# A change to a kernel

A Trainium2 kernel in raw Bass. Each change is traced through the code before it is run; then its result is given, and at the end why.

## The inputs

From the reference program:

~~~python
kernel_name = 'mk_adaln_d1_jaxref_r8_01c4a1'
_drawn_inputs = setup_inputs
def setup_inputs(seed: int=0):
    np.random.seed(seed)
    _w = jnp.asarray
    def _L0_attn_setup():
        import math
        import jax, jax.numpy as jnp
        import numpy as np
        IN_F, OUT_F, HID = (512, 512, 512)
        WINDOW, STRIPES = (6, 3)
        def make_sparse_mask(n_in=IN_F, n_out=OUT_F, window=WINDOW, stripes=STRIPES):
            m = np.zeros((n_in, n_out), dtype=np.float32)
            stride = int(math.sqrt(n_in))
            for k in range(stripes):
                ps = stride * k
                for i in range(0, n_in, window):
                    m[ps + i:ps + i + window, i:i + window] = 1.0
            mb = m.astype(bool)
            return jnp.asarray((mb | mb.T).astype(np.float32))
        key = jax.random.key(seed)
        k1, k2, k3, k4 = jax.random.split(key, 4)
        scale = 1.0 / math.sqrt(IN_F)
        x = jax.random.normal(k1, (8, 96, IN_F), dtype=jnp.float32)
        w1 = jax.random.normal(k2, (HID, IN_F), dtype=jnp.float32) * scale
        w2 = jax.random.normal(k3, (OUT_F, HID), dtype=jnp.float32) * scale
        b2 = jax.random.normal(k4, (OUT_F,), dtype=jnp.float32) * scale
        return {'x': x, 'w1': w1, 'w2': w2, 'b2': b2, 'sparse_mask': make_sparse_mask()}
    _L0_attn_in = _L0_attn_setup()
    def _L0_ffn_setup():
        import jax, jax.numpy as jnp
        import numpy as np
        NUM_EXPERTS = 32
        D_MODEL = 512
        TOP_K = 2
        key = jax.random.key(seed)
        k1, k2, k3, k4 = jax.random.split(key, 4)
        x = jax.random.normal(k1, (2, 256, D_MODEL), dtype=jnp.float32)
        gate_w = jax.random.normal(k2, (NUM_EXPERTS, D_MODEL), dtype=jnp.float32) * 0.02
        expert_w = jax.random.normal(k3, (NUM_EXPERTS, D_MODEL, D_MODEL), dtype=jnp.float32) * 0.02
        expert_b = jax.random.normal(k4, (NUM_EXPERTS, D_MODEL), dtype=jnp.float32) * 0.02
        return {'x': x, 'gate_w': gate_w, 'expert_w': expert_w, 'expert_b': expert_b}
    _L0_ffn_in = _L0_ffn_setup()
    _L0_c = _w((lambda *s: np.random.randn(*s).astype(np.float32) * 0.05)(4, 512))
    _L0_wmod = _w((lambda *s: np.random.randn(*s).astype(np.float32) * 0.05)(512, 6 * 512) * 512 ** (-0.5))
    _d = {'L0_attn_x': _L0_attn_in['x'], 'L0_attn_w1': _L0_attn_in['w1'], 'L0_attn_w2': _L0_attn_in['w2'], 'L0_attn_b2': _L0_attn_in['b2'], 'L0_attn_sparse_mask': _L0_attn_in['sparse_mask'], 'L0_ffn_gate_w': _L0_ffn_in['gate_w'], 'L0_ffn_expert_w': _L0_ffn_in['expert_w'], 'L0_ffn_expert_b': _L0_ffn_in['expert_b'], 'L0_c': _L0_c, 'L0_wmod': _L0_wmod}
    _x0 = _d['L0_attn_x']
    _d['L0_attn_x'] = jax.random.normal(jax.random.fold_in(jax.random.key(seed), 1), (4, 256, 512), dtype=_x0.dtype)
    del _x0
    return _d
def setup_inputs(seed=0):
    import zlib
    import numpy as np
    out = dict(_drawn_inputs(seed))
    spreads = {}
    factors = {'L0_attn_b2': 6.971, 'L0_ffn_expert_b': 8.0}
    for name, (base, spread) in spreads.items():
        noise = np.random.default_rng([zlib.crc32(name.encode()), seed]).standard_normal(out[name].shape)
        drawn = base * np.exp(spread * noise) if base else spread * noise
        out[name] = jnp.asarray(drawn.astype(out[name].dtype))
    for name, factor in factors.items():
        out[name] = (out[name] * factor).astype(out[name].dtype)
    return out
~~~

## The kernel

This version passes the check below. Parts that the changes do not touch are left out, as marked.

~~~python
from contextlib import ExitStack
import concourse.bass as bass
from concourse import mybir
F32 = mybir.dt.float32
F32R = mybir.dt.float32r
I32 = mybir.dt.int32
U32 = mybir.dt.uint32
ALU = mybir.AluOpType
ACT = mybir.ActivationFunctionType
AX_X = mybir.AxisListType.X
P = 128
D = 512
NC = D // P
T = 1024
NT = T // P
NB = 4
PAIR = NT // NB
E = 32
K = 2
NOV = (K * T - 1) // P
NCOL = 48
RING = 8
UNIT = NC * D
FIRST = 8
SPLIT = 2
GA, SB, CB, GB = range(4)
ROW_SA, COL_SA, ROW_CA, COL_CA = range(4)
ROW = {GA: 4, SB: 5, CB: 6, GB: 7}
M_JOBS = 8
Y_RING = 8
AHEAD = 6
EPS = 1e-5
EMPTY = 4096.0
C_ID, C_TRI, C_ONE, C_IOTA = 0, 128, 256, 384
C_UP, C_INC, C_PID = 512, 512 + E + 1, 512 + 2 * E + 1
C_ALL = C_PID + K * NT
def adaln_moe(nc, x, w1, w2t, b2, maskt, gatet, wexp, bexp, ct, wmod, consts, out):
    ctx = ExitStack()
    with ctx:
        def sb(name, shape, dt=F32):
            return ctx.enter_context(nc.sbuf_tensor(name, shape, dt))
        def psum(name, shape):
            return ctx.enter_context(nc.psum_tensor(name, shape, F32))
        def sem(name):
            return ctx.enter_context(nc.semaphore(name))
        h2_rows = nc.dram_tensor("h2_rows", [T, D], F32).ap()
        y_rows = nc.dram_tensor("y_rows", [K * T, D], F32).ap()
        mod_rows = nc.dram_tensor("mod_rows", [4, NB, D], F32).ap()
        raw = sb("raw", [P, RING, UNIT])
        w_hi = sb("w_hi", [P, 2, NC, D], F32R)
        w_lo = sb("w_lo", [P, 2, NC, D], F32R)
# ... lines 52 to 55 left out
        xs = sb("xs", [P, NT, D])
# ... lines 57 to 59 left out
        bc = sb("bc", [P, 4, NB, D])
        g = sb("g", [P, 4, D])
        cst = sb("cst", [P, C_ALL])
        b2_bc = sb("b2_bc", [P, D])
        gate = sb("gate", [P, NC, E])
        c_raw = sb("c_raw", [P, NC, NB])
# ... lines 66 to 71 left out
        mv2 = sb("mv2", [P, NT, 2])
        rstd2 = sb("rstd2", [P, NT])
# ... lines 74 to 78 left out
        before = sb("before", [P, NT + 1, E])
# ... lines 80 to 85 left out
        over_cmp = sb("over_cmp", [E, 16])
        over_expert = sb("over_expert", [1, 16], I32)
        over_count = sb("over_count", [1, 1], I32)
        gather_at = sb("gather_at", [P, NCOL], U32)
        scatter_at = sb("scatter_at", [P, NCOL], U32)
        over_at = sb("over_at", [P, 2], U32)
        mod_tmp = g[0:NB, 2:4, :]
        row_sa, row_ca = bc[0:NB, GB, 2, :], bc[0:NB, GB, 1, :]
        row_of = [bc[0:NB, n, 3, :] for n in range(4)]
        ring_g = [h[:, c, :].bitcast(F32) for h in (attn_hi, attn_lo) for c in range(NC)]
        over_i = act[0:E, 0, 0:2 * P].bitcast(I32).rearrange("p (a m) -> p a m", a=2)
        over = act[0:E, 0, 2 * P:3 * P]
        place_f = act[:, 0, 3 * P:3 * P + 6 * K * NT].rearrange("p (a k n) -> p a k n", a=6, k=K)
# ... lines 99 to 115 left out
        ps_t = psum("ps_t", [P, 4, 512])
        ps_y = psum("ps_y", [P, 2, 512])
        ps_m = psum("ps_m", [P, 2, 512])
        ident = cst[:, C_ID:C_ID + P]
        tri = cst[:, C_TRI:C_TRI + P]
        ones = cst[:, C_ONE:C_ONE + P]
        iota = cst[:, C_IOTA:C_IOTA + P]
        upper = cst[0:E, C_UP:C_UP + E + 1]
        upper_inc = cst[0:E, C_INC:C_INC + E]
        pair_id = cst[:, C_PID:C_PID + K * NT].rearrange("p (k n) -> p k n", k=K)
        consts_landed = sem("consts_landed")
        params_landed = sem("params_landed")
        raw_landed = [sem(f"raw_landed{s}") for s in range(RING)]
        x_landed = [sem(f"x_landed{s}") for s in range(2)]
        mask_landed = sem("mask_landed")
        h2_written = [sem(f"h2_written{s}") for s in range(2)]
        bexp_landed = sem("bexp_landed")
        silu_done = sem("silu_done")
        hi_ready = sem("hi_ready")
        lo_ready = sem("lo_ready")
        m_done = sem("m_done")
        m_read = sem("m_read")
        gains_ready = sem("gains_ready")
        mod_stored = [sem(f"mod_stored{n}") for n in range(4)]
        mod_landed = [sem(f"mod_landed{n}") for n in range(4)]
        col_ready = sem("col_ready")
        attn_done = sem("attn_done")
# ... lines 143 to 159 left out
        h2_ready = sem("h2_ready")
# ... lines 161 to 175 left out
        place_ready = sem("place_ready")
        row_hot_ready = sem("row_hot_ready")
        col_one_ready = sem("col_one_ready")
# ... lines 179 to 205 left out
        ov_turn = sem("ov_turn")
        ov_done = sem("ov_done")
        rows_complete = sem("rows_complete")
        rows_landed = [sem(f"rows_landed{n}") for n in range(NT)]
        second_ready = sem("second_ready")
        sum_ready = sem("sum_ready")
        out_ready = [sem(f"out_ready_{w}") for w in ("pool", "dve")]
        stored = sem("stored")
        dve_chain = sem("dve_chain")
        pool_chain = sem("pool_chain")
        def unit_source(j):
            if j >= 2:
                return wmod.rearrange("(p c) n -> p c n", c=NC)[:, :, (j - 2) * D:(j - 1) * D]
            return (w1, w2t)[j].rearrange("(p c) n -> p c n", c=NC)
        def slot3(s):
            return raw[:, s, :].rearrange("p (c n) -> p c n", c=NC)
        block = ctx.enter_context(nc.Block())
        @block.sync
        def _(sp):
            sp.dma_start(c_raw[:], ct.rearrange("p (c b) -> p c b", c=NC)).then_inc(consts_landed, 16)
            sp.dma_start(cst[:], consts).then_inc(consts_landed, 16)
            def load_unit(j):
                sp.dma_start(slot3(j), unit_source(j)).then_inc(raw_landed[j], 16)
            load_unit(0)
            load_unit(1)
            sp.dma_start(g[:], maskt.rearrange("p (c n) -> p c n", c=NC)).then_inc(mask_landed, 16)
            x_v = x.rearrange("(n p) d -> p n d", p=P)
            for s in range(2):
                n = slice(s * NT // 2, (s + 1) * NT // 2)
                sp.dma_start(xs[:, n, :], x_v[:, n, :]).then_inc(x_landed[s], 16)
            load_unit(2)
            load_unit(3)
            sp.dma_start(b2_bc[:], b2.rearrange("(a n) -> a n", a=1).broadcast_to([P, D])
# ... lines 239 to 242 left out
            def load_expert(e, u):
                sp.dma_start(raw[:, u, :], wexp[bass.ds(e, 1), :, :].rearrange("a p n -> (a p) n")
                             ).then_inc(raw_landed[u], 16)
            def store_h2(n):
                sp.wait_ge(h2_ready, n + 1)
                sp.dma_start(h2_rows[n * P:(n + 1) * P, :], h2[:, n % 2, :]).then_inc(h2_written[n % 2], 16)
            for u in range(SPLIT):
                sp.wait_ge(lo_ready, 2 * u + 2)
                load_expert(u, u)
            def store_mod(n):
                if n in (GA, GB):
                    sp.wait_ge(gains_ready, 1 + (n == GB))
                else:
                    sp.wait_ge(m_read, ROW[n] + 1)
                sp.dma_start(mod_rows[n], row_of[n]).then_inc(mod_stored[n], 16)
            def broadcast(n):
                sp.wait_ge(mod_stored[n], 16)
                sp.dma_start(bc[:, n, :, :].rearrange("p b d -> p (b d)"),
                             mod_rows[n:n + 1].rearrange("a b d -> a (b d)").broadcast_to([P, NB * D])
                             ).then_inc(mod_landed[n], 16)
            def reload(u, job):
                sp.wait_ge(m_done, job + 1)
                load_expert(u, u)
            reload(2, ROW_SA)
# ... lines 267 to 275 left out
            broadcast(CB)
            for n in range(NT // 2):
                store_h2(n)
            reload(7, ROW[GB])
            for n in range(NT // 2, NT):
                store_h2(n)
            store_mod(GB)
            broadcast(GB)
            with sp.Fori(1, E // RING) as i:
                for u in range(RING):
                    sp.wait_ge(lo_ready, i * (2 * RING) + 2 * (SPLIT + u + 1 - RING))
                    load_expert(i * RING + u, u)
            sp.wait_ge(owner_ready, 2)
            count = sp.value_load(over_count[0:1, 0:1], min_val=0, max_val=NOV)
            sp.wait_ge(lo_ready, 2 * (SPLIT + E))
            with sp.If(count > 0):
                with sp.Fori(0, NOV) as q:
# ... lines 293 to 304 left out
            y_v = y_rows.rearrange("(k n p) d -> n p k d", p=P, k=K)
            for n in range(NT):
                sp.dma_start(raw[:, n, 0:K * D].rearrange("p (k d) -> p k d", k=K), y_v[n]
                             ).then_inc(rows_landed[n], 16)
            out_v = out.rearrange("b (a p) d -> (b a) p d", p=P)
            for n in range(NT):
                sp.wait_ge(out_ready[n % 2], n // 2 + 1)
                sp.dma_start(out_v[n], xs[:, n, :]).then_inc(stored, 16)
            sp.wait_ge(stored, 16 * NT)
        @block.scalar
        def _(a):
            s = nc.scalar
            a.wait_ge(consts_landed, 2 * 16)
            s.activation(c_silu[:], c_raw[:], ACT.Silu).then_inc(silu_done, 1)
            def split_hi(u, slot, h):
                c = slice(2 * h, 2 * h + 2)
                s.copy(w_hi[:, u % 2, c, :], slot3(slot)[:, c, :]).then_inc(hi_ready, 1)
            def read_m(job, dst, src):
                a.wait_ge(m_done, job + 1)
                s.copy(dst, src).then_inc(m_read, 1)
            def read_row(job, dst):
                read_m(job, dst, ps_m[0:NB, job % 2, :])
            def read_col(job, n):
                read_m(job, mod_col[:, n, :, :].rearrange("p c b -> p (c b)"), ps_m[:, job % 2, 0:NC * NB])
            def modulate(n):
                a.wait_ge(t_done, n + 1)
                if n == 0:
                    a.wait_ge(col_ready, 1)
                b = n // PAIR
                nt = norm[:, n % 2, :].rearrange("p (c m) -> p c m", c=NC)
                for c in range(NC):
                    s.activation(nt[:, c, :], ps_t[:, n % 2, c * P:(c + 1) * P], ACT.Identity,
                                 bias=mod_col[:, 0, c, b:b + 1], scale=mod_col[:, 1, c, b:b + 1]
                                 ).then_inc(ht_ready, 1)
                if n >= 2:
                    a.wait_ge(y_done, n - 1)
                a.wait_ge(ht_ready, NC * (n + 1))
                s.copy(ht_hi[:, :, (n % 2) * P:(n % 2 + 1) * P], nt).then_inc(ht_hi_done, 1)
            def gelu(n):
                a.wait_ge(y_read, n + 1)
                s.activation(act[:, n % 2, :], act[:, n % 2, :], ACT.Gelu).then_inc(gelu_done, 1)
            def copy_h2t(n):
                a.wait_ge(t2_done, n + 1)
                if n >= 2:
                    a.wait_ge(logits_done, n - 1)
                s.copy(g[:, n % 2, :], ps_t[:, 2 + n % 2, :]).then_inc(h2t_ready, 1)
            def expert_hi(e0, u, h):
                if isinstance(e0, int) and e0 + u < 2:
                    a.wait_ge(attn_done, NC)
                else:
                    a.wait_ge((half_used, expert_done)[h], e0 + u)
                if h == 0:
                    a.wait_ge(raw_landed[u % RING], e0 * 2 + 16 * (2 + u // RING))
                split_hi(u, u % RING, h)
            for u in range(SPLIT):
                a.wait_ge(raw_landed[u], 16)
                split_hi(u, u, 0)
                split_hi(u, u, 1)
            for c in range(NC):
                a.wait_ge(attn_read, c + 1)
                s.copy(attn_hi[:, c, :], h2[:, c % 2, :]).then_inc(attn_hi_done, 1)
            read_row(ROW_SA, row_sa)
            read_col(COL_SA, 0)
            read_row(ROW_CA, row_ca)
            read_col(COL_CA, 1)
            modulate(0)
            modulate(1)
            read_row(ROW[GA], row_of[GA])
            modulate(2)
            gelu(0)
            read_row(ROW[SB], row_of[SB])
            modulate(3)
            gelu(1)
            read_row(ROW[CB], row_of[CB])
            modulate(4)
            gelu(2)
            modulate(5)
            gelu(3)
            modulate(6)
            gelu(4)
            copy_h2t(0)
            modulate(7)
            gelu(5)
            copy_h2t(1)
            expert_hi(0, 0, 0)
            expert_hi(0, 0, 1)
            gelu(6)
            copy_h2t(2)
            gelu(7)
            copy_h2t(3)
            expert_hi(0, 1, 0)
            expert_hi(0, 1, 1)
            read_row(ROW[GB], row_of[GB])
            copy_h2t(4)
            copy_h2t(5)
            copy_h2t(6)
            copy_h2t(7)
            a.wait_ge(x2_ready, NT)
# ... lines 403 to 405 left out
            for h in range(2):
                a.wait_ge(share_t_done, h + 1)
                s.copy(share_t[:, h * 512:(h + 1) * 512], ps_t[0:E, 2 + h, :]).then_inc(share_t_read, 1)
            def rows_hi(e0, u):
                a.wait_ge(g_used, e0 + u + 1)
                a.wait_ge(expert_done, e0 + u)
                k = u % 2
                s.copy(ht_hi[:, :, k * P:(k + 1) * P], ps_t[:, k, :].rearrange("p (c m) -> p c m", c=NC)
                       ).then_inc(xt_hi_done, 1)
            def rows_out(e0, u):
                a.wait_ge(expert_done, e0 + u + 2)
                a.wait_ge(rows_left, e0 + u + 1)
                s.copy(ring_y[u % Y_RING], ps_m[:, u % 2, :]).then_inc(expert_read, 1)
            def pick_share(i, j):
                a.wait_ge(bias_done, i * PAIR + j + 1)
                s.copy(share_now[:, j, :], share_t[:, bass.ds(i * (PAIR * P) + j * P, P)]
                       ).then_inc(share_picked, 1)
            def step(i, u, last=False):
                rows_hi(i * RING, u + 1)
                more = not (last and u >= RING - 2)
                if more:
                    expert_hi(i * RING, u + 2, 0)
                rows_out(i * RING, u)
                if more:
                    expert_hi(i * RING, u + 2, 1)
                if u % 4 == 1:
                    pick_share(i, u // 4)
            a.wait_ge(share_t_read, 2)
            a.wait_ge(g_used, 1)
            s.copy(ht_hi[:, :, 0:P], ps_t[:, 0, :].rearrange("p (c m) -> p c m", c=NC)
                   ).then_inc(xt_hi_done, 1)
            with a.Fori(0, E // RING - 1) as i:
                for u in range(RING):
                    step(i, u)
# ... lines 440 to 442 left out
            with a.If(count > 0):
                with a.Fori(0, NOV) as q:
                    with a.If(count > q):
                        a.wait_ge(ov_w, 16 * q + 16)
                        s.copy(w_hi[:, 0, :, :], slot3(0)).then_inc(ov_hi, 1)
                        a.wait_ge(ov_t, q + 1)
                        s.copy(ht_hi[:, :, 0:P], ps_t[:, 0, :].rearrange("p (c m) -> p c m", c=NC)
                               ).then_inc(ov_hi, 1)
                        a.wait_ge(ov_y, q + 1)
                        s.copy(act[:, 0, :], ps_m[:, 0, :]).then_inc(ov_out, 1)
                    with a.Else():
                        a.nop()
# ... lines 455 to 463 left out
        def _(v):
            d = nc.vector
            linked = [0]
            def link(ins):
                linked[0] += 1
                ins.then_inc(dve_chain, 1)
                v.wait_ge(dve_chain, linked[0])
            def split_lo(j, slot, need):
                for h in range(2):
                    c = slice(2 * h, 2 * h + 2)
                    v.wait_ge(hi_ready, need + h + 1)
                    d.tensor_tensor(w_lo[:, j % 2, c, :], slot3(slot)[:, c, :],
                                    w_hi[:, j % 2, c, :].bitcast(F32), ALU.subtract).then_inc(lo_ready, 1)
            def expert_lo(e0, u):
                split_lo(u, u % RING, e0 * 2 + 2 * (SPLIT + u))
            def norm_stats(m, n, done):
                link(d.bn_stats(stats[:, n, :], xs[:, n, :]))
                d.bn_aggr(m[:, n, :], stats[:, n, :]).then_inc(done, 1)
            def norm_rows(n):
                if n >= 2:
                    v.wait_ge(ht_lo_done, n - 1)
                d.tensor_scalar(norm[:, n % 2, :], xs[:, n, :], mv[:, n, 0:1], rstd[:, n:n + 1],
                                ALU.subtract, ALU.mult).then_inc(norm_ready, 1)
            def mask_attn(c):
                v.wait_ge(attn_done, c + 1)
                if c >= 2:
                    v.wait_ge(attn_lo_done, c - 1)
                d.tensor_tensor(h2[:, c % 2, :], ps_t[:, c, :], g[:, c, :], ALU.mult).then_inc(attn_read, 1)
            def attn_lo_part(c):
                v.wait_ge(attn_hi_done, c + 1)
                d.tensor_tensor(attn_lo[:, c, :], h2[:, c % 2, :], attn_hi[:, c, :].bitcast(F32),
                                ALU.subtract).then_inc(attn_lo_done, 1)
            def ht_lo_part(n):
                v.wait_ge(ht_hi_done, n + 1)
                m = slice((n % 2) * P, (n % 2 + 1) * P)
                d.tensor_tensor(ht_lo[:, :, m], norm[:, n % 2, :].rearrange("p (c m) -> p c m", c=NC),
                                ht_hi[:, :, m].bitcast(F32), ALU.subtract).then_inc(ht_lo_done, 1)
            def add_b2(n):
                v.wait_ge(y_done, n + 1)
                if n >= 2:
                    v.wait_ge(x2_ready, n - 1)
                d.tensor_tensor(act[:, n % 2, :], ps_y[:, n % 2, :], b2_bc[:], ALU.add).then_inc(y_read, 1)
            def bound_gain(n, turn):
                v.wait_ge(m_read, ROW[n] + 1)
                row = row_of[n]
                link(d.tensor_scalar(mod_tmp[:, 0, :], row, 0.0, 2.0, ALU.is_ge, ALU.mult))
                link(d.tensor_scalar(mod_tmp[:, 0, :], mod_tmp[:, 0, :], -1.0, None, ALU.add))
                link(d.scalar_tensor_tensor(out=mod_tmp[:, 1, :], in0=row, scalar=-1.0, in1=row,
                                            op0=ALU.mult, op1=ALU.max))
                d.scalar_tensor_tensor(out=row, in0=mod_tmp[:, 1, :], scalar=0.25, in1=mod_tmp[:, 0, :],
                                       op0=ALU.max, op1=ALU.mult).then_inc(gains_ready, 1)
                v.wait_ge(gains_ready, turn + 1)
            def second_stats(n):
                v.wait_ge(x2_ready, n + 1)
                norm_stats(mv2, n, stats2_done)
            def scale_rows(n):
                v.wait_ge(rstd2_done, n + 1)
                b, row = n // PAIR, h2[:, n % 2, :]
                if n < 2:
                    v.wait_ge(attn_lo_done, NC)
                    v.wait_ge(mod_landed[SB], 16)
                    v.wait_ge(mod_landed[CB], 16)
                else:
                    v.wait_ge(t2_done, n - 1)
                    v.wait_ge(h2_written[n % 2], 16 * (n // 2))
                link(d.tensor_scalar(row, xs[:, n, :], mv2[:, n, 0:1], rstd2[:, n:n + 1],
                                     ALU.subtract, ALU.mult))
                link(d.scalar_tensor_tensor(out=row, in0=bc[:, CB, b, :], scalar=1.0, in1=row,
                                            op0=ALU.add, op1=ALU.mult))
                d.tensor_tensor(row, row, bc[:, SB, b, :], ALU.add).then_inc(h2_ready, 1)
            def pick(n):
                v.wait_ge(logits_done, n + 1)
                link(d.max(top[:, n, :], ps_t[:, 2 + n % 2, 0:E]))
                d.max_index(top_at[:, n % 2, :], top[:, n, :], ps_t[:, 2 + n % 2, 0:E]).then_inc(logits_read, 1)
            def pick_hot(b):
                n = slice(PAIR * b, PAIR * (b + 1))
                v.wait_ge(logits_read, PAIR * (b + 1))
                link(d.tensor_copy(top_e[:, :, n].rearrange("p k n -> p n k"), top_at[:, :, 0:K]))
                link(d.tensor_tensor(hot[:, :, n, :],
                                     iota[:, 0:E].unsqueeze(1).unsqueeze(1).broadcast_to([P, K, PAIR, E]),
                                     top_e[:, :, n].unsqueeze(3).broadcast_to([P, K, PAIR, E]), ALU.is_equal))
                link(d.tensor_tensor(prod[:, n, :], hot[:, 0, n, :], hot[:, 1, n, :], ALU.add))
                for m in range(PAIR * b, PAIR * (b + 1)):
                    d.tensor_tensor(before[:, m + 1, :], before[:, m, :], prod[:, m, :], ALU.add
                                    ).then_inc(picks_ready, 1)
                    v.wait_ge(picks_ready, m + 1)
            link(d.memset(before[:, 0, :], 0.0))
            split_lo(0, 0, 0)
            split_lo(1, 1, 2)
            for n in range(NT):
                if n % (NT // 2) == 0:
                    v.wait_ge(x_landed[n // (NT // 2)], 16)
                norm_stats(mv, n, stats_done)
            v.wait_ge(rstd_done, 1)
            norm_rows(0)
# ... lines 559 to 567 left out
            attn_lo_part(3)
            v.wait_ge(m_read, COL_CA + 1)
            d.tensor_scalar(mod_col[:, 1, :, :], mod_col[:, 1, :, :], 1.0, None, ALU.add
                            ).then_inc(col_ready, 1)
# ... lines 572 to 576 left out
            bound_gain(GA, 0)
            v.wait_ge(params_landed, 2 * 16)
            add_b2(0)
            ht_lo_part(2)
            norm_rows(4)
            add_b2(1)
            ht_lo_part(3)
            norm_rows(5)
            add_b2(2)
            ht_lo_part(4)
            norm_rows(6)
            second_stats(0)
            add_b2(3)
# ... lines 590 to 602 left out
            add_b2(6)
            second_stats(4)
            pick(1)
            scale_rows(3)
            add_b2(7)
            pick_hot(0)
            expert_lo(0, 0)
            second_stats(5)
            pick(2)
            scale_rows(4)
            bound_gain(GB, 1)
            second_stats(6)
            pick(3)
            scale_rows(5)
            pick_hot(1)
            expert_lo(0, 1)
            second_stats(7)
            pick(4)
            scale_rows(6)
            pick(5)
            scale_rows(7)
            pick_hot(2)
            pick(6)
            pick(7)
            pick_hot(3)
            d.tensor_tensor(w_tmp[:, 0, :], top[:, :, 1], top[:, :, 0], ALU.subtract).then_inc(exp_in, 1)
            v.wait_ge(total_done, 1)
            link(d.tensor_scalar(over_i[:, 0, :], ps_m[0:E, 0, 0:P], float(P - 1), None, ALU.add))
            link(d.tensor_scalar(over_i[:, 1, :], over_i[:, 0, :], 7, None, ALU.arith_shift_right))
            d.tensor_scalar(over[:], over_i[:, 1, :], -1.0, 0.0, ALU.add, ALU.max).then_inc(over_ready, 1)
            v.wait_ge(exp_done, 1)
            link(d.tensor_scalar(w_tmp[:, 2, :], w_tmp[:, 1, :], 1.0, None, ALU.add))
# ... lines 635 to 649 left out
            BOTH, RANK, OVER, LANE = range(4)
# ... lines 651 to 663 left out
            link(d.tensor_tensor(f_sum, f_sum, f_is, ALU.mult))
            d.tensor_tensor(f_col, f_sum, top_e[:], ALU.add).then_inc(place_ready, 1)
            v.wait_ge(place_ready, 1)
            d.tensor_tensor(col_one[:], iota[:, 0:NCOL].unsqueeze(1).broadcast_to([P, K * NT, NCOL]),
                            place_f[:, 4].rearrange("p k n -> p (k n)").unsqueeze(2).broadcast_to(
                                [P, K * NT, NCOL]), ALU.is_equal).then_inc(col_one_ready, 1)
            for k in range(K):
                d.tensor_tensor(row_hot[k],
                                iota.unsqueeze(1).broadcast_to([P, NT, P]),
                                place_f[:, 2, k, :].unsqueeze(2).broadcast_to([P, NT, P]), ALU.is_equal
                                ).then_inc(row_hot_ready, 1)
            v.wait_ge(table_done, 1)
            link(d.tensor_scalar(slot_f[:, 0, :], ps_t[:, 0, 0:NCOL], 0.0, EMPTY, ALU.is_equal, ALU.mult))
            link(d.scalar_tensor_tensor(out=slot_f[:, 1, :], in0=ps_t[:, 0, 0:NCOL], scalar=-1.0,
                                        in1=slot_f[:, 0, :], op0=ALU.add, op1=ALU.add))
            link(d.tensor_scalar(slot_f[:, 2, :], slot_f[:, 1, :], float(T), -float(T), ALU.is_ge,
                                 ALU.mult))
            d.tensor_tensor(gather_at[:], slot_f[:, 1, :], slot_f[:, 2, :], ALU.add).then_inc(slots_ready, 1)
            d.tensor_copy(scatter_at[:], slot_f[:, 1, :]).then_inc(slots_ready, 1)
            link(d.tensor_scalar(over_cmp[:], iota[0:E, 0:16], over_end[:, 0:1], None, ALU.is_ge))
            d.tensor_copy(over_count[:], over_base[0:1, E:E + 1]).then_inc(owner_ready, 1)
            v.wait_ge(owner_done, 1)
            d.tensor_scalar(over_expert[:], ps_y[0:1, 0, 0:16], float(E - 1), None, ALU.min
                            ).then_inc(owner_ready, 1)
            def rows_lo(e0, u):
                v.wait_ge(xt_hi_done, e0 + u + 1)
                k = u % 2
                d.tensor_tensor(ht_lo[:, :, k * P:(k + 1) * P],
                                ps_t[:, k, :].rearrange("p (c m) -> p c m", c=NC),
                                ht_hi[:, :, k * P:(k + 1) * P].bitcast(F32), ALU.subtract
                                ).then_inc(xt_lo_done, 1)
# ... lines 695 to 698 left out
            def bias(i, j):
                v.wait_ge(bias_done, i * PAIR + PAIR + j + 1)
                v.wait_ge(bias_added, i * PAIR + j + 1)
                d.tensor_tensor(h2[:, j, :], ps_y[:, j, :], bc[:, GB, bass.ds(i, 1), :].rearrange(
                    "p a d -> p (a d)"), ALU.mult).then_inc(bias_scaled, 1)
            def step(i, u, last=False):
                rows_lo(i * RING, u + 1)
                if not (last and u >= RING - 2):
                    expert_lo(i * RING, u + 2)
                if u % 4 == 3:
                    bias(i, u // 4)
# ... lines 710 to 715 left out
            with v.If(count > 0):
                with v.Fori(0, NOV) as q:
                    with v.If(count > q):
                        v.wait_ge(ov_hi, 2 * q + 1)
                        d.tensor_tensor(w_lo[:, 0, :, :], slot3(0), w_hi[:, 0, :, :].bitcast(F32),
                                        ALU.subtract).then_inc(ov_lo, 1)
                        v.wait_ge(ov_hi, 2 * q + 2)
                        d.tensor_tensor(ht_lo[:, :, 0:P], ps_t[:, 0, :].rearrange("p (c m) -> p c m", c=NC),
                                        ht_hi[:, :, 0:P].bitcast(F32), ALU.subtract).then_inc(ov_lo, 1)
                    with v.Else():
                        v.nop()
# ... lines 727 to 731 left out
            for n in range(NT):
                v.wait_ge(rows_landed[n], 16)
                v.wait_ge(second_ready, n + 1)
                row = raw[:, n, 0:D]
                link(d.scalar_tensor_tensor(out=row, in0=row, scalar=weight[:, 0, n:n + 1],
                                            in1=raw[:, n, D:2 * D], op0=ALU.mult, op1=ALU.add))
                if n % 2 == 0:
                    d.tensor_tensor(row, row, bc[:, GB, n // PAIR, :], ALU.mult).then_inc(sum_ready, 1)
                else:
                    link(d.tensor_tensor(row, row, bc[:, GB, n // PAIR, :], ALU.mult))
                    d.tensor_tensor(xs[:, n, :], xs[:, n, :], row, ALU.add).then_inc(out_ready[1], 1)
        @block.gpsimd
        def _(p):
            q7 = nc.gpsimd
            p.sem_inc(half_used, 1)
            p.sem_inc(expert_done, 1)
            p.sem_inc(expert_read, 2)
# ... lines 749 to 752 left out
            p.sem_inc(bias_added, PAIR)
            q7.memset(half[:], -0.5).then_inc(half_done, 1)
            p.wait_ge(half_done, 1)
            chained = [0]
            def link(ins):
                chained[0] += 1
                ins.then_inc(pool_chain, 1)
                p.wait_ge(pool_chain, chained[0])
            def power(m, out_, n0, n1, done):
                link(q7.tensor_scalar(out_[:, n0:n1], m[:, n0:n1, 1], EPS, None, ALU.add))
                q7.tensor_tensor(out_[:, n0:n1], out_[:, n0:n1], half[:, n0:n1], ALU.pow).then_inc(done, 1)
# ... lines 764 to 767 left out
            def add_attn(n):
                p.wait_ge(gelu_done, n + 1)
                if n == 0:
                    p.wait_ge(mod_landed[GA], 16)
                row = act[:, n % 2, :]
                link(q7.tensor_tensor(row, row, bc[:, GA, n // PAIR, :], ALU.mult))
                q7.tensor_tensor(xs[:, n, :], xs[:, n, :], row, ALU.add).then_inc(x2_ready, 1)
            def second_rstd(n):
                p.wait_ge(stats2_done, n + 1)
                power(mv2, rstd2, n, n + 1, rstd2_done)
# ... lines 778 to 790 left out
            def gather(at, s, done):
                q7.indirect_dma_start(ring_g[s], None, h2_rows, bass.IndirectOffsetOnAxis(ap=at, axis=0),
                                      bounds_check=T - 1, oob_is_err=False).then_inc(done, 16)
            def scatter(at, rows, done):
                q7.indirect_dma_start(y_rows, bass.IndirectOffsetOnAxis(ap=at, axis=0), rows, None,
                                      bounds_check=K * T - 1, oob_is_err=False).then_inc(done, 16)
# ... lines 797 to 824 left out
            with p.If(count > 0):
                with p.Fori(0, NOV) as q:
                    with p.If(count > q):
                        q7.tensor_copy(over_at[:, 0:1], gather_at[:, bass.ds(q + E, 1)]).then_inc(ov_at, 1)
                        q7.tensor_copy(over_at[:, 1:2], scatter_at[:, bass.ds(q + E, 1)]).then_inc(ov_at, 1)
                        p.wait_ge(ov_at, 2 * q + 2)
                        p.sem_inc(ov_turn, 1)
# ... lines 832 to 838 left out
                        p.nop()
                    p.nop()
                p.nop()
            with p.Else():
                p.nop()
            p.sem_inc(rows_complete, 1)
            for n in range(0, NT, 2):
                p.wait_ge(sum_ready, n // 2 + 1)
                q7.tensor_tensor(xs[:, n, :], xs[:, n, :], raw[:, n, 0:D], ALU.add).then_inc(out_ready[0], 1)
        @block.tensor
        def _(pe):
            t_ = nc.tensor
            def product(out_, l_hi, l_lo, r_hi, r_lo, chunks=range(NC)):
                for c in chunks:
                    t_.matmul(out_, l_hi(c), r_hi(c), start=(c == 0), stop=False)
                    t_.matmul(out_, l_hi(c), r_lo(c), start=False, stop=False)
                    ins = t_.matmul(out_, l_lo(c), r_hi(c), start=False, stop=(c == NC - 1))
                return ins
            def mod_row(slot, job):
                pe.wait_ge(raw_landed[slot], 16)
                if job >= 2:
                    pe.wait_ge(m_read, job - 1)
                for c in range(NC):
                    ins = t_.matmul(ps_m[0:NB, job % 2, :], c_silu[:, c, :], slot3(slot)[:, c, :],
                                    start=(c == 0), stop=(c == NC - 1))
                ins.then_inc(m_done, 1)
            def mod_columns(row, job):
                pe.wait_ge(m_read, job)
                for c in range(NC):
                    ins = t_.transpose(ps_m[:, job % 2, c * NB:(c + 1) * NB], row[:, c * P:(c + 1) * P],
                                       ident[0:NB, 0:NB])
                ins.then_inc(m_done, 1)
            def transposes(n):
                pe.wait_ge(norm_ready, n + 1)
                if n < 2:
                    pe.wait_ge(attn_read, n + 1)
                else:
                    pe.wait_ge(ht_ready, NC * (n - 1))
                for c in range(NC):
                    ins = t_.transpose(ps_t[:, n % 2, c * P:(c + 1) * P], norm[:, n % 2, c * P:(c + 1) * P],
                                       ident)
                ins.then_inc(t_done, 1)
            def attention(n):
                pe.wait_ge(ht_lo_done, n + 1)
                if n == 0:
                    pe.wait_ge(attn_lo_done, NC)
                if n >= 2:
                    pe.wait_ge(y_read, n - 1)
                m = slice((n % 2) * P, (n % 2 + 1) * P)
                product(ps_y[:, n % 2, :], lambda c: ht_hi[:, c, m], lambda c: ht_lo[:, c, m],
                        lambda c: attn_hi[:, c, :], lambda c: attn_lo[:, c, :]).then_inc(y_done, 1)
            def transposes2(n):
                pe.wait_ge(h2_ready, n + 1)
                if n < 2:
                    pe.wait_ge(attn_read, NC)
                else:
                    pe.wait_ge(logits_read, n - 1)
                for c in range(NC):
                    ins = t_.transpose(ps_t[:, 2 + n % 2, c * P:(c + 1) * P], h2[:, n % 2, c * P:(c + 1) * P],
                                       ident)
                ins.then_inc(t2_done, 1)
            def logits(n):
                pe.wait_ge(h2t_ready, n + 1)
                for c in range(NC):
                    ins = t_.matmul(ps_t[:, 2 + n % 2, 0:E], g[:, n % 2, c * P:(c + 1) * P], gate[:, c, :],
                                    start=(c == 0), stop=(c == NC - 1))
                ins.then_inc(logits_done, 1)
            def ranks(n0, n1):
                pe.wait_ge(picks_ready, n1)
                o = ps_m[:, 1, n0 * E:n1 * E]
                t_.matmul(o, tri, prod[:, n0:n1, :].rearrange("p n e -> p (n e)"), start=True, stop=False)
                t_.matmul(o, ones, before[:, n0:n1, :].rearrange("p n e -> p (n e)"), start=False, stop=True
                          ).then_inc(ranks_done, n1 - n0)
            pe.wait_ge(lo_ready, 2 * SPLIT)
            for c in range(NC):
                m = slice(c * P, (c + 1) * P)
                product(ps_t[:, c, :], lambda q: w_hi[:, 0, q, m], lambda q: w_lo[:, 0, q, m],
                        lambda q: w_hi[:, 1, q, :], lambda q: w_lo[:, 1, q, :]).then_inc(attn_done, 1)
            pe.wait_ge(silu_done, 1)
            mod_row(2, ROW_SA)
            mod_columns(row_sa, COL_SA)
            transposes(0)
            mod_row(3, ROW_CA)
            mod_columns(row_ca, COL_CA)
            transposes(1)
            mod_row(4, ROW[GA])
# ... lines 925 to 983 left out
            def transpose_rows(e0, u):
                pe.wait_ge(gathered[u % 8], e0 * 2 + 16 * (u // 8 + 1))
                for c in range(NC):
                    ins = t_.transpose(ps_t[:, u % 2, c * P:(c + 1) * P],
                                       ring_g[u % 8][:, c * P:(c + 1) * P], ident)
                ins.then_inc(g_used, 1)
# ... lines 990 to 994 left out
            def bias(i, j):
                pe.wait_ge(share_picked, i * PAIR + j + 1)
                pe.wait_ge(bias_scaled, i * PAIR + j + 1)
                t_.matmul(ps_y[:, j, :], share_now[:, j, :], b_exp,
                          start=True, stop=True).then_inc(bias_done, 1)
# ... lines 1000 to 1047 left out
def kernel(L0_attn_x, L0_attn_w1, L0_attn_w2, L0_attn_b2, L0_attn_sparse_mask, L0_ffn_gate_w,
# ... lines 1049 to 1052 left out
    def chunked(a):
        return np.ascontiguousarray(a.reshape(NC, P, -1).transpose(1, 0, 2).reshape(P, -1))
# ... lines 1055 to 1072 left out
    args = [nc.dram_tensor(n, v.shape, mybir.dt.from_np(v.dtype), kind="ExternalInput").ap()
            for n, v in arrays.items()]
    out = nc.dram_tensor("out_0", (NB, PAIR * P, D), F32, kind="ExternalOutput").ap()
# ... lines 1076 to 1079 left out
~~~

## The check

Each version is built for the chip and then run in the instruction-level simulator with its race detector on. The run must end, and the outputs must be finite and agree with the reference within bounds. A version can fail by a data race, a semaphore race, a deadlock, NaN or inf, wrong values, a read of memory that it has not written, or a refusal by the build. The simulator fills memory that was never written with NaN and refuses most reads of bytes that still belong to an earlier tile. The race detector takes semaphore waits and drains, with what follows from them, as order. Queue order serves between TensorE's matmuls and transposes, except in the row-tile case below; on another engine it does not order a compute instruction's write after an earlier compute instruction's read, whatever the distance. It also counts as data races, when nothing orders them, two engines on one PSUM bank and 32-partition quadrant, reads included; two matmuls from different row tiles of one tiling mode into one bank and quadrant; and two Pool instructions in which different Q7 cores both read or both write the same 16 partitions, the cores being counted from each operand's start partition. A wait on an engine's compute instruction covers its earlier compute instructions. Most reads of SBUF or PSUM bytes last written under another tensor's name are refused, padding included.

## Change 1, to the kernel above

~~~diff
--- before.py
+++ after.py
@@ -89,7 +89,7 @@
         gather_at = sb("gather_at", [P, NCOL], U32)
         scatter_at = sb("scatter_at", [P, NCOL], U32)
         over_at = sb("over_at", [P, 2], U32)
-        mod_tmp = g[0:NB, 2:4, :]
+        mod_tmp = act[0:NB, :, :]
         row_sa, row_ca = bc[0:NB, GB, 2, :], bc[0:NB, GB, 1, :]
         row_of = [bc[0:NB, n, 3, :] for n in range(4)]
         ring_g = [h[:, c, :].bitcast(F32) for h in (attn_hi, attn_lo) for c in range(NC)]
@@ -123,9 +123,11 @@
         upper = cst[0:E, C_UP:C_UP + E + 1]
         upper_inc = cst[0:E, C_INC:C_INC + E]
         pair_id = cst[:, C_PID:C_PID + K * NT].rearrange("p (k n) -> p k n", k=K)
+        c_landed = sem("c_landed")
         consts_landed = sem("consts_landed")
         params_landed = sem("params_landed")
         raw_landed = [sem(f"raw_landed{s}") for s in range(RING)]
+        half_landed = [sem(f"half_landed{j}") for j in range(SPLIT)]
         x_landed = [sem(f"x_landed{s}") for s in range(2)]
         mask_landed = sem("mask_landed")
         h2_written = [sem(f"h2_written{s}") for s in range(2)]
@@ -209,7 +211,8 @@
         rows_landed = [sem(f"rows_landed{n}") for n in range(NT)]
         second_ready = sem("second_ready")
         sum_ready = sem("sum_ready")
-        out_ready = [sem(f"out_ready_{w}") for w in ("pool", "dve")]
+        out_ready = sem("out_ready")
+        last_ready = sem("last_ready")
         stored = sem("stored")
         dve_chain = sem("dve_chain")
         pool_chain = sem("pool_chain")
@@ -222,13 +225,16 @@
         block = ctx.enter_context(nc.Block())
         @block.sync
         def _(sp):
-            sp.dma_start(c_raw[:], ct.rearrange("p (c b) -> p c b", c=NC)).then_inc(consts_landed, 16)
-            sp.dma_start(cst[:], consts).then_inc(consts_landed, 16)
+            sp.dma_start(c_raw[:], ct.rearrange("p (c b) -> p c b", c=NC)).then_inc(c_landed, 16)
             def load_unit(j):
                 sp.dma_start(slot3(j), unit_source(j)).then_inc(raw_landed[j], 16)
-            load_unit(0)
-            load_unit(1)
+            for h in range(2):
+                for j in range(SPLIT):
+                    c = slice(2 * h, 2 * h + 2)
+                    sp.dma_start(slot3(j)[:, c, :], unit_source(j)[:, c, :]
+                                 ).then_inc((half_landed, raw_landed)[h][j], 16)
             sp.dma_start(g[:], maskt.rearrange("p (c n) -> p c n", c=NC)).then_inc(mask_landed, 16)
+            sp.dma_start(cst[:], consts).then_inc(consts_landed, 16)
             x_v = x.rearrange("(n p) d -> p n d", p=P)
             for s in range(2):
                 n = slice(s * NT // 2, (s + 1) * NT // 2)
@@ -247,11 +253,11 @@
                 sp.wait_ge(h2_ready, n + 1)
                 sp.dma_start(h2_rows[n * P:(n + 1) * P, :], h2[:, n % 2, :]).then_inc(h2_written[n % 2], 16)
             for u in range(SPLIT):
-                sp.wait_ge(lo_ready, 2 * u + 2)
+                sp.wait_ge(lo_ready, 2 * SPLIT)
                 load_expert(u, u)
             def store_mod(n):
-                if n in (GA, GB):
-                    sp.wait_ge(gains_ready, 1 + (n == GB))
+                if n == GA:
+                    sp.wait_ge(gains_ready, 1)
                 else:
                     sp.wait_ge(m_read, ROW[n] + 1)
                 sp.dma_start(mod_rows[n], row_of[n]).then_inc(mod_stored[n], 16)
@@ -279,8 +285,6 @@
             reload(7, ROW[GB])
             for n in range(NT // 2, NT):
                 store_h2(n)
-            store_mod(GB)
-            broadcast(GB)
             with sp.Fori(1, E // RING) as i:
                 for u in range(RING):
                     sp.wait_ge(lo_ready, i * (2 * RING) + 2 * (SPLIT + u + 1 - RING))
@@ -308,13 +312,16 @@
                              ).then_inc(rows_landed[n], 16)
             out_v = out.rearrange("b (a p) d -> (b a) p d", p=P)
             for n in range(NT):
-                sp.wait_ge(out_ready[n % 2], n // 2 + 1)
+                if n < NT - 1:
+                    sp.wait_ge(out_ready, n + 1)
+                else:
+                    sp.wait_ge(last_ready, 1)
                 sp.dma_start(out_v[n], xs[:, n, :]).then_inc(stored, 16)
             sp.wait_ge(stored, 16 * NT)
         @block.scalar
         def _(a):
             s = nc.scalar
-            a.wait_ge(consts_landed, 2 * 16)
+            a.wait_ge(c_landed, 16)
             s.activation(c_silu[:], c_raw[:], ACT.Silu).then_inc(silu_done, 1)
             def split_hi(u, slot, h):
                 c = slice(2 * h, 2 * h + 2)
@@ -324,6 +331,9 @@
                 s.copy(dst, src).then_inc(m_read, 1)
             def read_row(job, dst):
                 read_m(job, dst, ps_m[0:NB, job % 2, :])
+            def read_row_cb():
+                a.wait_ge(m_done, ROW[CB] + 1)
+                s.activation(row_of[CB], ps_m[0:NB, ROW[CB] % 2, :], ACT.Copy, bias=1.0).then_inc(m_read, 1)
             def read_col(job, n):
                 read_m(job, mod_col[:, n, :, :].rearrange("p c b -> p (c b)"), ps_m[:, job % 2, 0:NC * NB])
             def modulate(n):
@@ -356,10 +366,10 @@
                 if h == 0:
                     a.wait_ge(raw_landed[u % RING], e0 * 2 + 16 * (2 + u // RING))
                 split_hi(u, u % RING, h)
-            for u in range(SPLIT):
-                a.wait_ge(raw_landed[u], 16)
-                split_hi(u, u, 0)
-                split_hi(u, u, 1)
+            for h in range(2):
+                for j in range(SPLIT):
+                    a.wait_ge((half_landed, raw_landed)[h][j], 16)
+                    split_hi(j, j, h)
             for c in range(NC):
                 a.wait_ge(attn_read, c + 1)
                 s.copy(attn_hi[:, c, :], h2[:, c % 2, :]).then_inc(attn_hi_done, 1)
@@ -373,9 +383,12 @@
             modulate(2)
             gelu(0)
             read_row(ROW[SB], row_of[SB])
+            for u in range(2):
+                for h in range(2):
+                    expert_hi(0, u, h)
             modulate(3)
             gelu(1)
-            read_row(ROW[CB], row_of[CB])
+            read_row_cb()
             modulate(4)
             gelu(2)
             modulate(5)
@@ -386,14 +399,10 @@
             modulate(7)
             gelu(5)
             copy_h2t(1)
-            expert_hi(0, 0, 0)
-            expert_hi(0, 0, 1)
             gelu(6)
             copy_h2t(2)
             gelu(7)
             copy_h2t(3)
-            expert_hi(0, 1, 0)
-            expert_hi(0, 1, 1)
             read_row(ROW[GB], row_of[GB])
             copy_h2t(4)
             copy_h2t(5)
@@ -430,6 +439,12 @@
                     expert_hi(i * RING, u + 2, 1)
                 if u % 4 == 1:
                     pick_share(i, u // 4)
+            a.wait_ge(gains_ready, 2)
+            a.dma_start(mod_rows[GB], row_of[GB]).then_inc(mod_stored[GB], 16)
+            a.wait_ge(mod_stored[GB], 16)
+            a.dma_start(bc[:, GB, :, :].rearrange("p b d -> p (b d)"),
+                        mod_rows[GB:GB + 1].rearrange("a b d -> a (b d)").broadcast_to([P, NB * D])
+                        ).then_inc(mod_landed[GB], 16)
             a.wait_ge(share_t_read, 2)
             a.wait_ge(g_used, 1)
             s.copy(ht_hi[:, :, 0:P], ps_t[:, 0, :].rearrange("p (c m) -> p c m", c=NC)
@@ -468,14 +483,14 @@
                 linked[0] += 1
                 ins.then_inc(dve_chain, 1)
                 v.wait_ge(dve_chain, linked[0])
-            def split_lo(j, slot, need):
+            def split_lo(j, slot, h, before):
+                c = slice(2 * h, 2 * h + 2)
+                v.wait_ge(hi_ready, before + 1)
+                d.tensor_tensor(w_lo[:, j % 2, c, :], slot3(slot)[:, c, :],
+                                w_hi[:, j % 2, c, :].bitcast(F32), ALU.subtract).then_inc(lo_ready, 1)
+            def expert_lo(e0, u):
                 for h in range(2):
-                    c = slice(2 * h, 2 * h + 2)
-                    v.wait_ge(hi_ready, need + h + 1)
-                    d.tensor_tensor(w_lo[:, j % 2, c, :], slot3(slot)[:, c, :],
-                                    w_hi[:, j % 2, c, :].bitcast(F32), ALU.subtract).then_inc(lo_ready, 1)
-            def expert_lo(e0, u):
-                split_lo(u, u % RING, e0 * 2 + 2 * (SPLIT + u))
+                    split_lo(u, u % RING, h, e0 * 2 + 2 * (SPLIT + u) + h)
             def norm_stats(m, n, done):
                 link(d.bn_stats(stats[:, n, :], xs[:, n, :]))
                 d.bn_aggr(m[:, n, :], stats[:, n, :]).then_inc(done, 1)
@@ -526,11 +541,10 @@
                 else:
                     v.wait_ge(t2_done, n - 1)
                     v.wait_ge(h2_written[n % 2], 16 * (n // 2))
-                link(d.tensor_scalar(row, xs[:, n, :], mv2[:, n, 0:1], rstd2[:, n:n + 1],
-                                     ALU.subtract, ALU.mult))
-                link(d.scalar_tensor_tensor(out=row, in0=bc[:, CB, b, :], scalar=1.0, in1=row,
-                                            op0=ALU.add, op1=ALU.mult))
-                d.tensor_tensor(row, row, bc[:, SB, b, :], ALU.add).then_inc(h2_ready, 1)
+                link(d.scalar_tensor_tensor(out=row, in0=xs[:, n, :], scalar=mv2[:, n, 0:1],
+                                            in1=bc[:, CB, b, :], op0=ALU.subtract, op1=ALU.mult))
+                d.scalar_tensor_tensor(out=row, in0=row, scalar=rstd2[:, n:n + 1], in1=bc[:, SB, b, :],
+                                       op0=ALU.mult, op1=ALU.add).then_inc(h2_ready, 1)
             def pick(n):
                 v.wait_ge(logits_done, n + 1)
                 link(d.max(top[:, n, :], ps_t[:, 2 + n % 2, 0:E]))
@@ -548,8 +562,9 @@
                                     ).then_inc(picks_ready, 1)
                     v.wait_ge(picks_ready, m + 1)
             link(d.memset(before[:, 0, :], 0.0))
-            split_lo(0, 0, 0)
-            split_lo(1, 1, 2)
+            for h in range(2):
+                for j in range(SPLIT):
+                    split_lo(j, j, h, 2 * h + j)
             for n in range(NT):
                 if n % (NT // 2) == 0:
                     v.wait_ge(x_landed[n // (NT // 2)], 16)
@@ -580,6 +595,8 @@
             ht_lo_part(2)
             norm_rows(4)
             add_b2(1)
+            expert_lo(0, 0)
+            expert_lo(0, 1)
             ht_lo_part(3)
             norm_rows(5)
             add_b2(2)
@@ -606,16 +623,13 @@
             scale_rows(3)
             add_b2(7)
             pick_hot(0)
-            expert_lo(0, 0)
             second_stats(5)
             pick(2)
             scale_rows(4)
-            bound_gain(GB, 1)
             second_stats(6)
             pick(3)
             scale_rows(5)
             pick_hot(1)
-            expert_lo(0, 1)
             second_stats(7)
             pick(4)
             scale_rows(6)
@@ -672,6 +686,9 @@
                                 iota.unsqueeze(1).broadcast_to([P, NT, P]),
                                 place_f[:, 2, k, :].unsqueeze(2).broadcast_to([P, NT, P]), ALU.is_equal
                                 ).then_inc(row_hot_ready, 1)
+            v.wait_ge(col_one_ready, 1)
+            v.wait_ge(row_hot_ready, K)
+            bound_gain(GB, 1)
             v.wait_ge(table_done, 1)
             link(d.tensor_scalar(slot_f[:, 0, :], ps_t[:, 0, 0:NCOL], 0.0, EMPTY, ALU.is_equal, ALU.mult))
             link(d.scalar_tensor_tensor(out=slot_f[:, 1, :], in0=ps_t[:, 0, 0:NCOL], scalar=-1.0,
@@ -735,11 +752,11 @@
                 row = raw[:, n, 0:D]
                 link(d.scalar_tensor_tensor(out=row, in0=row, scalar=weight[:, 0, n:n + 1],
                                             in1=raw[:, n, D:2 * D], op0=ALU.mult, op1=ALU.add))
-                if n % 2 == 0:
+                if n < NT - 1:
                     d.tensor_tensor(row, row, bc[:, GB, n // PAIR, :], ALU.mult).then_inc(sum_ready, 1)
                 else:
                     link(d.tensor_tensor(row, row, bc[:, GB, n // PAIR, :], ALU.mult))
-                    d.tensor_tensor(xs[:, n, :], xs[:, n, :], row, ALU.add).then_inc(out_ready[1], 1)
+                    d.tensor_tensor(xs[:, n, :], xs[:, n, :], row, ALU.add).then_inc(last_ready, 1)
         @block.gpsimd
         def _(p):
             q7 = nc.gpsimd
@@ -842,9 +859,9 @@
             with p.Else():
                 p.nop()
             p.sem_inc(rows_complete, 1)
-            for n in range(0, NT, 2):
-                p.wait_ge(sum_ready, n // 2 + 1)
-                q7.tensor_tensor(xs[:, n, :], xs[:, n, :], raw[:, n, 0:D], ALU.add).then_inc(out_ready[0], 1)
+            for n in range(NT - 1):
+                p.wait_ge(sum_ready, n + 1)
+                q7.tensor_tensor(xs[:, n, :], xs[:, n, :], raw[:, n, 0:D], ALU.add).then_inc(out_ready, 1)
         @block.tensor
         def _(pe):
             t_ = nc.tensor
@@ -909,12 +926,17 @@
                 t_.matmul(o, tri, prod[:, n0:n1, :].rearrange("p n e -> p (n e)"), start=True, stop=False)
                 t_.matmul(o, ones, before[:, n0:n1, :].rearrange("p n e -> p (n e)"), start=False, stop=True
                           ).then_inc(ranks_done, n1 - n0)
-            pe.wait_ge(lo_ready, 2 * SPLIT)
-            for c in range(NC):
-                m = slice(c * P, (c + 1) * P)
-                product(ps_t[:, c, :], lambda q: w_hi[:, 0, q, m], lambda q: w_lo[:, 0, q, m],
-                        lambda q: w_hi[:, 1, q, :], lambda q: w_lo[:, 1, q, :]).then_inc(attn_done, 1)
+            for h in range(2):
+                pe.wait_ge(lo_ready, SPLIT * (h + 1))
+                for c in range(NC):
+                    m = slice(c * P, (c + 1) * P)
+                    ins = product(ps_t[:, c, :], lambda q: w_hi[:, 0, q, m], lambda q: w_lo[:, 0, q, m],
+                                  lambda q: w_hi[:, 1, q, :], lambda q: w_lo[:, 1, q, :],
+                                  range(2 * h, 2 * h + 2))
+                    if h == 1:
+                        ins.then_inc(attn_done, 1)
             pe.wait_ge(silu_done, 1)
+            pe.wait_ge(consts_landed, 16)
             mod_row(2, ROW_SA)
             mod_columns(row_sa, COL_SA)
             transposes(0)
~~~

### Trace

1. The hunks, in the diff's order.
- `mod_tmp` moves from `g[0:NB, 2:4, :]` to `act[0:NB, :, :]`.
- Semaphores `c_landed`, `half_landed[2]` and `last_ready` are added, and `out_ready` becomes single.
- SP loads `c_raw` on `c_landed`, loads w1/w2t in halves, and loads `cst` after the mask. The first expert loads wait on `lo_ready` 4. The GB store and broadcast leave SP, and the output waits change.
- Scalar waits on `c_landed` and splits in half-major order. `read_row_cb` adds 1.0. The `expert_hi(0, 0..1)` calls move up, and the GB store and broadcast DMAs arrive.
- Vector gets a per-half `split_lo`, a two-op `scale_rows`, `expert_lo` moved up, `bound_gain(GB, 1)` moved down, and the final sums changed.
- Pool adds rows 0..6.
- PE runs the first product in two halves and waits on `consts_landed` 16.

2. Split loads. SP issues (h0,j0), (h0,j1), (h1,j0), (h1,j1). The h0 pair increments `half_landed[j]` and the h1 pair increments `raw_landed[j]`, 16 each. Scalar waits for each at 16 before `split_hi(j, j, h)`. No two in-flight DMAs share a semaphore, so the Trainium skill's DMA warning about partial counts does not bite. `raw_landed[0]` stands at 16 and the expert load brings 32. `expert_hi` with e0=0, u=0 waits for 16*(2+0)=32, so the counts agree.

3. hi/lo order. Scalar emits `hi_ready` 1..4 for (h0,j0), (h0,j1), (h1,j0), (h1,j1). Vector's `split_lo(j, j, h, 2 * h + j)` waits on 1, 2, 3, 4 in that order. The parameter `before` hides the buffer only inside that function, which does not use the buffer. `expert_lo(0, 0)` waits on 2*2+0+1=5 and then 6, and expert 1 waits on 7 and 8. In the loops, e0=24, u=7 gives 48+18+h+1, the same as the old `need + h + 1`.

4. Could SP overwrite a slot that is still being read? Slot 0's second half is subtracted by the third `split_lo`. SP waits `2 * SPLIT` = 4, which covers all four subtractions and the copies they waited for.

5. PE product. For h=0 PE waits `lo_ready` 2 and runs chunks 0,1 in four banks, with start at c==0 only. For h=1 it waits 4 and runs chunks 2,3, with stop at c==3. The four groups are open together, but each has its own bank `ps_t[:, c, :]`. The clear by `first_mm` is confined to its bank, by the Trainium skill's PSUM page, so no sum is lost. `attn_done` is incremented only at h==1. Vector reads bank 0 after 1 while PE is in banks 1..3, so there is no collision.

6. Constants. Is `cst` read before it lands? Scalar's Silu reads only `c_raw`, after `c_landed` 16. PE takes `ident` first in `mod_columns`, after `consts_landed` 16. Vector's `iota` reads come after `logits_done`, hence after PE's wait. The only increment is now 16, and both printed waits suit it. A hidden wait on 32 would hang, but none is printed.

7. `expert_hi` moved up. It overwrites `w_hi[:, 0..1]`. The old readers are the PE product and Vector's subtractions. The wait is `attn_done` 4, and PE had first waited on `lo_ready` 4, so both are covered. `expert_lo` overwrites `w_lo` after `hi_ready` 5, which follows the same `attn_done`.

8. Does the move create a cycle? Vector sits in `expert_lo(0, 0)` after `add_b2(1)` until Scalar passes modulate(2), gelu(0), the SB row and `expert_hi`.
- gelu(0) needs `add_b2(0)`, which is earlier on Vector.
- modulate(2) needs `norm_rows(2)` and PE's transpose. Part of that region is left out, but `ht_lo_part(2)` already forced modulate(2) to be done.
- The SB row already preceded modulate(3) on Scalar, and Vector's next old instruction was `ht_lo_part(3)`, which needs modulate(3). So `m_done` for SB cannot depend on Vector work past `add_b2(1)`.
- The expert loads need only `lo_ready` 4 on SP, before `reload(2, ROW_SA)`.

There is no cycle.

9. CB and `scale_rows`. `read_row_cb` stores m+1.0 from bank ROW[CB]%2=0. Its bias is an immediate, and `m_read` still rises by 1. Rows become ((x-mean)*(1+cb))*rstd+sb, which equals the old ((x-mean)*rstd)*(1+cb)+sb up to rounding. The in-place second op follows a `link`. Both ops take SBUF tensors starting at partition 0, so the quadrant hang does not arise. The printed users of `bc[:, CB]` are only here.

10. `mod_tmp` in `act`, turn GA. The writes to act rows 0..3 precede `add_b2(0)` on Vector. The last read increments `gains_ready`, and `v.wait_ge(gains_ready, turn + 1)` closes the write-after-read before `add_b2(0)`. Gelu and Pool touch `act` only after `y_read`. `mod_tmp` is [4, 2, 512], as before.

11. `mod_tmp`, turn GB. Former users of `act` are Pool's `add_attn(7)`, closed by `x2_ready` 8 in `second_stats(7)`, then `over_i`, `over` and `place_f`. `place_f` takes columns 384..479 of half 0, inside the overwritten span. Its printed readers are the `col_one` and `row_hot` instructions. The new waits `col_one_ready` 1 and `row_hot_ready` K=2 close those reads. `over` (columns 256..383) is consumed after `over_ready` by an engine whose lines are left out. The column placement that follows on Vector needs the overflow base, which suggests that read was waited for, but this line is not printed. Aliases in the left-out lines 99 to 115 also stay unknown.

12. GB DMAs on Scalar. Scalar waits `gains_ready` 2, stores, waits `mod_stored[GB]` 16, then broadcasts over `bc[:, GB]`. That region includes `row_sa`, `row_ca` and `row_of[GB]`. PE's reads of the first two ended before Scalar's `read_col`, which waits `m_done`. The third is closed by the store's wait. ACT may issue plain DMAs. Is there a deadlock? `bound_gain(GB, 1)` needs `m_read` 8, given on Scalar earlier, and placement work that needs Scalar's earlier exp. Scalar does not wait for landing. Vector's wait on `mod_landed[GB]` is left out. If it stood before the new `bound_gain`, it would hang, but its first printed uses, `bias` and the final sums, are all later.

13. SP at GA waits `gains_ready` 1, unchanged. Removing GB from SP takes away no wait that its expert loop needs, since that loop waits on `lo_ready` from 16+2*(2+0+1-8)=6 at u=0.

14. Final sums. Vector increments `sum_ready` for n=0..6, Pool waits n+1 and raises `out_ready` to 7, and SP waits 1..7. Row 7 goes through `link`, Vector's add and `last_ready` 1. Each row is added once. Each of these semaphores has one incrementing engine, so no wait can be met by another's increment.

15. Weighing. No printed line yields a race, a hang or a wrong value. The riskiest new access is `bound_gain(GB, 1)` writing over `place_f` in `act`. The line that closes it is `v.wait_ge(row_hot_ready, K)`, with `col_one_ready` beside it. The remaining doubt is a left-out reader of `act` such as `over`, which would make a data race, or the place of the `mod_landed[GB]` wait. The forecast is that the version passes.

Verdict before the run: it passes the check (chance of passing: 80 in 100).

### Result

The version passed the check.

## Why change 1 passed

A near version failed with a data race:

~~~text
RaceCondition: Single-core race (core 0)
WRITE(act) without proper synchronization with prior op READ(act) which is DVE instruction #155, but this WRITE is only synchronized with DVE instructions through #154.
Prior Instruction I-1053 : DVE TensorTensor wait:S[place_ready]>=1 out=[dt.float32@g_set+1024:[[2048, 128], [1, 768]]] in=[dt.float32@cst_set+384:[[593, 128], [0, 16], [1, 48]], dt.float32@act_set+448:[[1024, 128], [1, 16], [0, 48]]] op=AluOpType.is_equal  update:S[col_one_ready]++1
[cut]
~~~

From that version to this one:

~~~diff
--- before.py
+++ after.py
@@ -687,4 +687,6 @@
                                 place_f[:, 2, k, :].unsqueeze(2).broadcast_to([P, NT, P]), ALU.is_equal
                                 ).then_inc(row_hot_ready, 1)
+            v.wait_ge(col_one_ready, 1)
+            v.wait_ge(row_hot_ready, K)
             bound_gain(GB, 1)
             v.wait_ge(table_done, 1)
~~~

`bound_gain(GB, 1)` now runs after the placement work and writes `mod_tmp`, which the change moved to `act[0:NB, :, :]`. Its first write, `mod_tmp[:, 0, :]`, covers columns 0..511 of `act` on partitions 0..3. `place_f` holds columns 384..479 there.

The `col_one` instruction reads `place_f[:, 4]`, at 384 + 4*16 = 448. The two `row_hot` instructions read `place_f[:, 2, k, :]`, at 416..431. `v.wait_ge(col_one_ready, 1)` and `v.wait_ge(row_hot_ready, K)` make these reads complete before the write.

The near version lacks exactly those two waits. Its message names the read at `act_set+448` with update `S[col_one_ready]++1`, DVE #155, while the write is ordered only through #154, likely the instruction behind `place_ready`. The writer is not printed; it is likely the first `tensor_scalar` of `bound_gain`. The `row_hot` reads had the same gap, which the message does not name.

The deciding rule is the checker's: queue order on Vector does not order a write after an earlier read. The message also puts `col_one` at `g_set+1024`, the first column of the old `mod_tmp`, so the old home would have overlapped it.

Chip effect of the near version: not run. The Trainium skill's PSUM page calls the Vector queue strict FIFO, so harm from this write after a read is doubtful.

The trace in hindsight. The forecast was right. Step 11 decided it: it placed `place_f` at columns 384..479 and named both waits.

Step 6, "both printed waits suit it": after the change one printed wait on `consts_landed` remains, PE's at 16; Scalar's is on `c_landed`. Step 9, "The printed users of `bc[:, CB]` are only here": `read_row_cb`, `store_mod` and `broadcast(CB)` also touch it. Neither alters the finding.

Step 11's reader of `over` and aliases in left-out lines, step 12's place of the `mod_landed[GB]` wait, and step 6's possible hidden wait on 32 rested on unprinted lines. The pass settles them for the checker: no race reported and no hang.

To carry over. When scratch is moved into a reused buffer and its writer is placed later, list the live views over those columns and check for a wait or an explicit drain that covers each last reader, even one on the same Vector queue.
